# Feed-forward with ternary weights: a reordered first group, with the opening quantisation moved to the Vector engine

A Trainium2 kernel in raw Bass, reviewed for correctness before it was run.

## The reference

~~~python
import numpy as np
import jax
import jax.numpy as jnp
def _softmax(x, axis=-1):
    return jax.nn.softmax(x, axis=axis)
def _gelu(x):
    return jax.nn.gelu(x, approximate=True)
def _silu(x):
    return jax.nn.silu(x)
def _sigmoid(x):
    return jax.nn.sigmoid(x)
def _layernorm(x, axis=-1, eps=1e-05):
    m = jnp.mean(x, axis=axis, keepdims=True)
    v = jnp.var(x, axis=axis, keepdims=True)
    return (x - m) / jnp.sqrt(v + eps)
def _scatter_add(tgt, idx, src, axis=0):
    return tgt.at[idx].add(src)
def _segment_sum(src, seg, n):
    return jax.ops.segment_sum(src, seg, n)
kernel_name = 'mk_sandwich_d2_jaxref_r4_243eb2'
def setup_inputs(seed: int=0):
    np.random.seed(seed)
    _w = jnp.asarray
    def _L0_attn_setup():
        import jax, jax.numpy as jnp
        import numpy as np
        import math
        H = 512
        NH = 16
        HD = H // NH
        THETA = 10000.0
        def rotate_half(x):
            x1, x2 = (x[..., :HD // 2], x[..., HD // 2:])
            return jnp.concatenate((-x2, x1), axis=-1)
        def rope_tables(seq_len, dtype):
            inv_freq = 1.0 / THETA ** (np.arange(0, HD, 2, dtype=np.float32) / HD)
            t = np.arange(seq_len, dtype=np.float32)
            freqs = np.einsum('i,j->ij', t, inv_freq)
            emb = np.concatenate((freqs, freqs), axis=-1)
            return (jnp.asarray(np.cos(emb), dtype), jnp.asarray(np.sin(emb), dtype))
        key = jax.random.key(seed)
        ks = jax.random.split(key, 5)
        B, S = (2, 512)
        scale = 1.0 / math.sqrt(H)
        return {'hidden_states': jax.random.normal(ks[0], (B, S, H), jnp.float32), 'Wq': jax.random.normal(ks[1], (H, H), jnp.float32) * scale, 'Wk': jax.random.normal(ks[2], (H, H), jnp.float32) * scale, 'Wv': jax.random.normal(ks[3], (H, H), jnp.float32) * scale, 'Wo': jax.random.normal(ks[4], (H, H), jnp.float32) * scale}
    _L0_attn_in = _L0_attn_setup()
    def _L0_ffn_setup():
        import jax, jax.numpy as jnp
        import numpy as np
        DIM_IN = 512
        DIM_HIDDEN = 2048
        key = jax.random.key(seed)
        k_x, k_g, k_u, k_d = jax.random.split(key, 4)
        s_in = 1.0 / np.sqrt(DIM_IN)
        s_hid = 1.0 / np.sqrt(DIM_HIDDEN)
        x = jax.random.normal(k_x, (4, 512, DIM_IN), dtype=jnp.float32)
        w_gate = jax.random.uniform(k_g, (DIM_HIDDEN, DIM_IN), jnp.float32, -s_in, s_in)
        w_up = jax.random.uniform(k_u, (DIM_HIDDEN, DIM_IN), jnp.float32, -s_in, s_in)
        w_down = jax.random.uniform(k_d, (DIM_IN, DIM_HIDDEN), jnp.float32, -s_hid, s_hid)
        return {'x': x, 'w_gate': w_gate, 'w_up': w_up, 'w_down': w_down}
    _L0_ffn_in = _L0_ffn_setup()
    def _L1_attn_setup():
        import jax, jax.numpy as jnp
        import numpy as np
        EPS = 1e-06
        H, NOPE, ROPE, VD = (16, 128, 64, 128)
        QHD = NOPE + ROPE
        SCALE = QHD ** (-0.5)
        THETA = 10000.0
        def rmsnorm(x, w):
            x32 = x.astype(jnp.float32)
            var = jnp.mean(x32 * x32, axis=-1, keepdims=True)
            return (w * (x32 * jax.lax.rsqrt(var + EPS))).astype(x.dtype)
        def rope_cos_sin(seq_len):
            inv_freq = 1.0 / THETA ** (jnp.arange(0, ROPE, 2, dtype=jnp.float32) / ROPE)
            t = jnp.arange(seq_len, dtype=jnp.float32)
            freqs = jnp.outer(t, inv_freq)
            emb = jnp.concatenate([freqs, freqs], -1)
            return (jnp.cos(emb), jnp.sin(emb))
        def rotate_half(x):
            x1, x2 = (x[..., :x.shape[-1] // 2], x[..., x.shape[-1] // 2:])
            return jnp.concatenate([-x2, x1], axis=-1)
        key = jax.random.key(seed)
        ks = jax.random.split(key, 6)
        B, S, D = (2, 512, 512)
        return {'hidden_states': jax.random.normal(ks[0], (B, S, D), jnp.float32), 'q_a_w': jax.random.normal(ks[1], (384, D), jnp.float32) * 0.02, 'q_a_ln_w': jnp.ones((384,), jnp.float32), 'q_b_w': jax.random.normal(ks[2], (H * QHD, 384), jnp.float32) * 0.02, 'kv_a_w': jax.random.normal(ks[3], (128 + ROPE, D), jnp.float32) * 0.02, 'kv_a_ln_w': jnp.ones((128,), jnp.float32), 'kv_b_w': jax.random.normal(ks[4], (H * (NOPE + VD), 128), jnp.float32) * 0.02, 'o_w': jax.random.normal(ks[5], (D, H * VD), jnp.float32) * 0.02}
    _L1_attn_in = _L1_attn_setup()
    def _L1_ffn_setup():
        import jax, jax.numpy as jnp
        import numpy as np
        GROUP_SIZE = 64
        def ternary_quant(w_fp32, g=GROUP_SIZE):
            w = w_fp32.astype(jnp.bfloat16)
            w_g = w.reshape(-1, g)
            scale = jnp.clip(jnp.mean(jnp.abs(w_g), axis=-1, keepdims=True), 1e-08, None)
            q = jnp.clip(jnp.round(w_g / scale), -1, 1)
            w_hat = (q * scale).reshape(w.shape)
            return w + jax.lax.stop_gradient(w_hat - w)
        def rms_norm(x):
            eps = jnp.finfo(x.dtype).eps.astype(jnp.float32)
            xf = x.astype(jnp.float32)
            inv = jax.lax.rsqrt(jnp.mean(xf * xf, axis=-1, keepdims=True) + eps)
            return (xf * inv).astype(x.dtype)
        key = jax.random.key(seed)
        k1, k2, k3 = jax.random.split(key, 3)
        B, S, D = (2, 512, 512)
        H = 4 * D
        x = jax.random.normal(k1, (B, S, D), dtype=jnp.float32).astype(jnp.bfloat16)
        w_gate_up = jax.random.normal(k2, (2 * H, D), dtype=jnp.float32) * 0.02
        w_proj = jax.random.normal(k3, (D, H), dtype=jnp.float32) * 0.02
        return {'x': x, 'w_gate_up': w_gate_up, 'w_proj': w_proj}
    _L1_ffn_in = _L1_ffn_setup()
    _d = {'L0_attn_hidden_states': _L0_attn_in['hidden_states'], 'L0_attn_Wq': _L0_attn_in['Wq'], 'L0_attn_Wk': _L0_attn_in['Wk'], 'L0_attn_Wv': _L0_attn_in['Wv'], 'L0_attn_Wo': _L0_attn_in['Wo'], 'L0_ffn_w_gate': _L0_ffn_in['w_gate'], 'L0_ffn_w_up': _L0_ffn_in['w_up'], 'L0_ffn_w_down': _L0_ffn_in['w_down'], 'L1_attn_q_a_w': _L1_attn_in['q_a_w'], 'L1_attn_q_a_ln_w': _L1_attn_in['q_a_ln_w'], 'L1_attn_q_b_w': _L1_attn_in['q_b_w'], 'L1_attn_kv_a_w': _L1_attn_in['kv_a_w'], 'L1_attn_kv_a_ln_w': _L1_attn_in['kv_a_ln_w'], 'L1_attn_kv_b_w': _L1_attn_in['kv_b_w'], 'L1_attn_o_w': _L1_attn_in['o_w'], 'L1_ffn_w_gate_up': _L1_ffn_in['w_gate_up'], 'L1_ffn_w_proj': _L1_ffn_in['w_proj']}
    _x0 = _d['L0_attn_hidden_states']
    _d['L0_attn_hidden_states'] = jax.random.normal(jax.random.fold_in(jax.random.key(seed), 1), (2, 1024, 512), dtype=_x0.dtype)
    del _x0
    return _d
def reference(L0_attn_hidden_states, L0_attn_Wq, L0_attn_Wk, L0_attn_Wv, L0_attn_Wo, L0_ffn_w_gate, L0_ffn_w_up, L0_ffn_w_down, L1_attn_q_a_w, L1_attn_q_a_ln_w, L1_attn_q_b_w, L1_attn_kv_a_w, L1_attn_kv_a_ln_w, L1_attn_kv_b_w, L1_attn_o_w, L1_ffn_w_gate_up, L1_ffn_w_proj):
    def _L0_attn_ref(hidden_states, Wq, Wk, Wv, Wo):
        import jax, jax.numpy as jnp
        import numpy as np
        import math
        H = 512
        NH = 16
        HD = H // NH
        THETA = 10000.0
        def rotate_half(x):
            x1, x2 = (x[..., :HD // 2], x[..., HD // 2:])
            return jnp.concatenate((-x2, x1), axis=-1)
        def rope_tables(seq_len, dtype):
            inv_freq = 1.0 / THETA ** (np.arange(0, HD, 2, dtype=np.float32) / HD)
            t = np.arange(seq_len, dtype=np.float32)
            freqs = np.einsum('i,j->ij', t, inv_freq)
            emb = np.concatenate((freqs, freqs), axis=-1)
            return (jnp.asarray(np.cos(emb), dtype), jnp.asarray(np.sin(emb), dtype))
        B, S, _ = hidden_states.shape
        def proj(W):
            y = jnp.einsum('bsh,oh->bso', hidden_states, W)
            return y.reshape(B, S, NH, HD).transpose(0, 2, 1, 3)
        q, k, v = (proj(Wq), proj(Wk), proj(Wv))
        cos, sin = rope_tables(S, hidden_states.dtype)
        cos, sin = (cos[None, None], sin[None, None])
        q = q * cos + rotate_half(q) * sin
        k = k * cos + rotate_half(k) * sin
        scores = jnp.einsum('bhqd,bhkd->bhqk', q, k) / math.sqrt(HD)
        causal = jnp.triu(jnp.ones((S, S), bool), k=1)
        scores = jnp.where(causal, -jnp.inf, scores)
        attn = jax.nn.softmax(scores, axis=-1)
        out = jnp.einsum('bhqk,bhkd->bhqd', attn, v)
        out = out.transpose(0, 2, 1, 3).reshape(B, S, H)
        return jnp.einsum('bsh,oh->bso', out, Wo)
    def _L0_ffn_ref(x, w_gate, w_up, w_down):
        import jax, jax.numpy as jnp
        import numpy as np
        DIM_IN = 512
        DIM_HIDDEN = 2048
        gate = jnp.einsum('bsd,hd->bsh', x, w_gate)
        up = jnp.einsum('bsd,hd->bsh', x, w_up)
        gated = jax.nn.silu(gate) * up
        return jnp.einsum('bsh,dh->bsd', gated, w_down)
    def _L1_attn_ref(hidden_states, q_a_w, q_a_ln_w, q_b_w, kv_a_w, kv_a_ln_w, kv_b_w, o_w):
        import jax, jax.numpy as jnp
        import numpy as np
        EPS = 1e-06
        H, NOPE, ROPE, VD = (16, 128, 64, 128)
        QHD = NOPE + ROPE
        SCALE = QHD ** (-0.5)
        THETA = 10000.0
        def rmsnorm(x, w):
            x32 = x.astype(jnp.float32)
            var = jnp.mean(x32 * x32, axis=-1, keepdims=True)
            return (w * (x32 * jax.lax.rsqrt(var + EPS))).astype(x.dtype)
        def rope_cos_sin(seq_len):
            inv_freq = 1.0 / THETA ** (jnp.arange(0, ROPE, 2, dtype=jnp.float32) / ROPE)
            t = jnp.arange(seq_len, dtype=jnp.float32)
            freqs = jnp.outer(t, inv_freq)
            emb = jnp.concatenate([freqs, freqs], -1)
            return (jnp.cos(emb), jnp.sin(emb))
        def rotate_half(x):
            x1, x2 = (x[..., :x.shape[-1] // 2], x[..., x.shape[-1] // 2:])
            return jnp.concatenate([-x2, x1], axis=-1)
        B, S, D = hidden_states.shape
        q_a = hidden_states @ q_a_w.T
        q = rmsnorm(q_a, q_a_ln_w) @ q_b_w.T
        q = q.reshape(B, S, H, QHD).transpose(0, 2, 1, 3)
        q_nope, q_pe = (q[..., :NOPE], q[..., NOPE:])
        ckv_full = hidden_states @ kv_a_w.T
        ckv, k_pe_raw = (ckv_full[..., :128], ckv_full[..., 128:])
        kv = rmsnorm(ckv, kv_a_ln_w) @ kv_b_w.T
        kv = kv.reshape(B, S, H, NOPE + VD).transpose(0, 2, 1, 3)
        k_nope, v = (kv[..., :NOPE], kv[..., NOPE:])
        k_pe = k_pe_raw.reshape(B, 1, S, ROPE)
        cos, sin = rope_cos_sin(S)
        cos, sin = (cos[None, None], sin[None, None])
        q_pe = q_pe * cos + rotate_half(q_pe) * sin
        k_pe = k_pe * cos + rotate_half(k_pe) * sin
        query = jnp.concatenate([q_nope, q_pe], -1)
        key_s = jnp.concatenate([k_nope, jnp.broadcast_to(k_pe, (B, H, S, ROPE))], -1)
        scores = jnp.einsum('bhqd,bhkd->bhqk', query, key_s) * SCALE
        causal = jnp.tril(jnp.ones((S, S), bool))
        scores = jnp.where(causal[None, None], scores, -jnp.inf)
        probs = jax.nn.softmax(scores.astype(jnp.float32), axis=-1).astype(query.dtype)
        attn = jnp.einsum('bhqk,bhkd->bhqd', probs, v)
        attn = attn.transpose(0, 2, 1, 3).reshape(B, S, H * VD)
        return attn @ o_w.T
    def _L1_ffn_ref(x, w_gate_up, w_proj):
        import jax, jax.numpy as jnp
        import numpy as np
        GROUP_SIZE = 64
        def ternary_quant(w_fp32, g=GROUP_SIZE):
            w = w_fp32.astype(jnp.bfloat16)
            w_g = w.reshape(-1, g)
            scale = jnp.clip(jnp.mean(jnp.abs(w_g), axis=-1, keepdims=True), 1e-08, None)
            q = jnp.clip(jnp.round(w_g / scale), -1, 1)
            w_hat = (q * scale).reshape(w.shape)
            return w + jax.lax.stop_gradient(w_hat - w)
        def rms_norm(x):
            eps = jnp.finfo(x.dtype).eps.astype(jnp.float32)
            xf = x.astype(jnp.float32)
            inv = jax.lax.rsqrt(jnp.mean(xf * xf, axis=-1, keepdims=True) + eps)
            return (xf * inv).astype(x.dtype)
        wq_gu = ternary_quant(w_gate_up)
        gu = jnp.einsum('bsd,hd->bsh', x, wq_gu)
        gate, up = jnp.split(gu, 2, axis=-1)
        h = jax.nn.silu(gate) * up
        hn = rms_norm(h)
        wq_p = ternary_quant(w_proj)
        return jnp.einsum('bsh,dh->bsd', hn, wq_p)
    x = L0_attn_hidden_states
    x = x + _layernorm(_L0_attn_ref(_layernorm(x, axis=-1), L0_attn_Wq, L0_attn_Wk, L0_attn_Wv, L0_attn_Wo), axis=-1)
    x = x + _layernorm(_L0_ffn_ref(_layernorm(x, axis=-1), L0_ffn_w_gate, L0_ffn_w_up, L0_ffn_w_down), axis=-1)
    x = x + _layernorm(_L1_attn_ref(_layernorm(x, axis=-1), L1_attn_q_a_w, L1_attn_q_a_ln_w, L1_attn_q_b_w, L1_attn_kv_a_w, L1_attn_kv_a_ln_w, L1_attn_kv_b_w, L1_attn_o_w), axis=-1)
    x = x + _layernorm(_L1_ffn_ref(_layernorm(x, axis=-1), L1_ffn_w_gate_up, L1_ffn_w_proj), axis=-1)
    return x
_drawn_inputs = setup_inputs
def setup_inputs(seed=0):
    import zlib
    import numpy as np
    out = dict(_drawn_inputs(seed))
    spreads = {'L1_attn_q_a_ln_w': (1.0, 0.2), 'L1_attn_kv_a_ln_w': (1.0, 0.2)}
    factors = {}
    for name, (base, spread) in spreads.items():
        noise = np.random.default_rng([zlib.crc32(name.encode()), seed]).standard_normal(out[name].shape)
        drawn = base * np.exp(spread * noise) if base else spread * noise
        out[name] = jnp.asarray(drawn.astype(out[name].dtype))
    for name, factor in factors.items():
        out[name] = (out[name] * factor).astype(out[name].dtype)
    return out
~~~

## The kernel before

This version passed the check below.

Parts that the change does not touch are left out, as marked.

~~~python
from contextlib import ExitStack
import numpy as np
import concourse.bass as bass
from concourse import mybir
F32 = mybir.dt.float32
F32R = mybir.dt.float32r
BF16 = mybir.dt.bfloat16
ACT = mybir.ActivationFunctionType
ALU = mybir.AluOpType
AX = mybir.AxisListType
P = 128
D = 512
KT = D // P
B, S = 2, 1024
TB = S // P
NT = B * TB
SPAN = 512
QT = SPAN // P
EPS_LN = 1e-5
MASKED = -1e30
NH = 16
HD0 = D // NH
HALF0 = HD0 // 2
HID = 4 * D
HG = 256
NG = HID // HG
NOPE, ROPE, VD, LAT, QL = 128, 64, 128, 128, 384
QHD = NOPE + ROPE
HALF1 = ROPE // 2
EPS_RMS = 1e-6
SCALE0, SCALE1 = float(HD0) ** -0.5, float(QHD) ** -0.5
EPS_F32 = float(np.finfo(np.float32).eps)
GROUP = 64
THREE = [(0, 0), (0, 1), (1, 0)]
# ... lines 35 to 38 left out
class Mem:
    def __init__(self, nc, ctx, tag, sems):
        self.nc, self.ctx, self.tag, self.sems = nc, ctx, tag, sems
    def sb(self, name, shape, dt=F32):
        return self.ctx.enter_context(self.nc.sbuf_tensor(f"{self.tag}_{name}", shape, dt))
    def ps(self, name, shape, dt=F32):
        return self.ctx.enter_context(self.nc.psum_tensor(f"{self.tag}_{name}", shape, dt))
    def sem(self, name):
        handle = self.nc.alloc_semaphore(name=f"{self.tag}_{name}")
# ... lines 48 to 68 left out
def transpose_weights(nc, m, ident, jobs, loads):
    RING = 4
# ... lines 71 to 113 left out
def norm_transposed(nc, m, ident, src, tiles, xT_hl, loads=()):
    x = m.sb("x", [P, tiles, D])
    RING, LAG = 4, 2
# ... lines 117 to 193 left out
def residual(nc, m, tiles, src, dst, y_of, attn=None):
    RING, LAG = 4, 2
# ... lines 196 to 284 left out
def qkv_layer0(nc, m, batch, xT_hl, W_hl, rope, q, k, v):
# ... lines 286 to 292 left out
    with nc.Block() as block:
# ... lines 294 to 321 left out
        def _(pool):
            for t in range(TB):
                b, tt = batch, t
                for w, out in enumerate((q, k)):
                    pool.wait_ge(read[w], t + 1)
                    view = lambda x: x[:, t % 2, w, :].rearrange("p (g d) -> p g d", g=KT)
                    nc.gpsimd.tensor_tensor(out[:, b * KT:(b + 1) * KT, tt, :], view(direct), view(crossed),
                                            ALU.add).then_inc(rotated, 1)
        @block.scalar
        def _(act):
# ... lines 332 to 337 left out
GROUP_HEADS = 4
STEPS = 3 * QT
AHEAD = 2
RING0 = 4
MAX_PARTS = [(t, c) for t in range(TB) for c in range(0, (t + 1) * P, SPAN)]
M_AT = [0, 2, 2, 1, 1, 1, 2, 1, 1, 1, 0, 0]
# ... lines 344 to 415 left out
def each_head(eng, turns, per_turn, run):
    G = GROUP_HEADS
# ... lines 418 to 428 left out
def attention_layer0(nc, m, ident, ident_bf, mask, q, k, v, out):
    HB = 2 * GROUP_HEADS
    turns = B * NH // HB
    QW = 3 * HD0
    KW = QW + 2
    VW = 3 * HD0
# ... lines 435 to 479 left out
    def _(pe):
        pe.sem_inc(values_done, RING0)
        pe.wait_ge(rows_set, 4)
        def run(events, it):
            for kind, h, n, seen in events:
# ... lines 485 to 514 left out
                elif kind == "Z":
                    s, kt, c, diagonal = step_of(n)
                    if kt == 0:
                        pe.wait_ge(bank_free[s], (seen[1] if s else seen["first maxima"]) + 1)
                    pe.wait_ge(exp_done, seen["Z"] + 1)
                    last = pe.matmul(sbank[:, n % 2, c:SPAN], k_stack[0:KW, hp, kt * P:(kt + 1) * P],
# ... lines 521 to 537 left out
    def _(act):
# ... lines 539 to 542 left out
        def run(events, it):
            for kind, h, n, seen in events:
# ... lines 545 to 561 left out
                elif kind == "O":
                    act.wait_ge(values_done, seen["P"] + RING0 - (0 if isinstance(seen["P"], int) and seen["P"] == STEPS * B * NH else 1))
                    act.wait_ge(o_read, seen["O"])
                    j, group = h % GROUP_HEADS, h // GROUP_HEADS % 2
# ... lines 566 to 572 left out
    def _(dve):
        dve.wait_ge(ones_set, 1)
        for par in range(2):
            nc.vector.tensor_copy(k_stack[QW:KW, par, :], ones[QW:KW, :].to_broadcast([2, S])).then_inc(rows_set, 1)
        nc.vector.tensor_copy(v_stage[:, :, :, 2 * HD0:VW].rearrange("p a t c -> p (a t) c"),
                              ones[:, :, None].to_broadcast([P, 2 * TB, HD0])).then_inc(rows_set, 1)
        dve.sem_inc(max_done, 2)
        dve.sem_inc(o_read, 1)
        def run(events, it):
            for kind, h, n, seen in events:
                hp = h % 2
                if kind == "M":
                    t, c = MAX_PARTS[n]
                    dve.wait_ge(max_full, seen["M"] + 1)
                    nc.vector.tensor_reduce(negmax[:, hp, n:n + 1], mbank[:, n % 2, 0:min(SPAN, (t + 1) * P - c)],
                                            AX.X, ALU.max, negate=True).then_inc(max_done, 1)
                elif kind == "E":
                    step = head_of(it, h) * 3 + n
# ... lines 591 to 600 left out
                    nc.vector.tensor_tensor(negmax_hl[:, hp, n, :, 1], span, f32(negmax_hl[:, hp, n, :, 0]),
                                            ALU.subtract).then_inc(max_split, 1)
                elif kind == "L" and not by_pool(n):
                    _, _, c, _ = step_of(n)
                    r = n % RING0
                    dve.wait_ge(exp_done, seen["L"] + 3)
                    nc.vector.tensor_tensor(probs_hl[:, r, 1, c:SPAN], probs[:, r, c:SPAN],
                                            f32(probs_hl[:, r, 0, c:SPAN]), ALU.subtract).then_inc(low_done[0], 1)
                elif kind == "C" and n % 2:
                    dve.wait_ge(bank_full[1], seen[1])
                    nc.vector.tensor_copy(k_stack[0:QW, hp, n // 2 * SPAN:(n // 2 + 1) * SPAN], xbank[0:QW, 1, :]
                                          ).then_inc(bank_free[1], 1)
                elif kind == "O":
# ... lines 614 to 616 left out
                    nc.vector.tensor_tensor(dst.rearrange("p o t -> p (o t)"), obank[0:HD0, n, :], o_low_rows[:, n, :],
                                            ALU.add).then_inc(o_read, 1)
                elif kind == "I":
                    dve.wait_ge(o_high, seen["O"])
                    part = sum_rows[:, (h // GROUP_HEADS - 1) % 2].rearrange("p s t -> p (s t)")[:, n * P:(n + 1) * P]
                    nc.vector.reciprocal(part, part).then_inc(inverse_done, 1)
        each_head(dve, turns, HB, run)
    @block.gpsimd
    def _(pool):
# ... lines 626 to 631 left out
        def split(dst, x, high_at, low_at, count):
            w = x.shape[-1]
            for i in high_at:
                nc.gpsimd.tensor_tensor(dst[:, :, i * w:(i + 1) * w], x, ones[:, :, None].to_broadcast([P, TB, w]),
                                        ALU.mult).then_inc(copied, 1)
            pool_wait(copied, count + len(high_at))
            return nc.gpsimd.tensor_tensor(dst[:, :, low_at * w:(low_at + 1) * w], x, f32(dst[:, :, 0:w]), ALU.subtract)
        def run(events, it):
            for kind, h, n, seen in events:
# ... lines 641 to 655 left out
                elif kind == "L" and by_pool(n):
# ... lines 657 to 659 left out
                    nc.gpsimd.tensor_tensor(probs_hl[:, r, 1, c:SPAN], probs[:, r, c:SPAN],
                                            f32(probs_hl[:, r, 0, c:SPAN]), ALU.subtract).then_inc(low_done[1], 1)
                elif kind == "Q":
                    pool_wait(inverse_done, seen["I"])
                    rows = out[:, bass.ds(group_of(it, h - GROUP_HEADS), 1), n * SPAN:(n + 1) * SPAN]
                    rows = rows.rearrange("p o t -> p (o t)")
                    nc.gpsimd.tensor_tensor(rows, rows, sum_rows[:, (h // GROUP_HEADS - 1) % 2, n, :],
                                            ALU.mult).then_inc(o_done, 1)
        each_head(pool, turns, HB, run)
        pool.wait_ge(o_done, 2 * B * NH // GROUP_HEADS + 1)
SCORES_AT = [[[0], [1, 2], [3], []], [[0, 1], [], [2], [], [3], [], [], []]]
OUTPUTS_AT = [[[], [], [0, 1], [2, 3]], [[0], [1], [2], [3], [], [], [], []]]
# ... lines 672 to 708 left out
WORK = 3
def numbered(events, before):
    seen, uses, sources = dict(before), 0, {}
    for kind, h, s, n in events:
# ... lines 713 to 721 left out
        seen[kind] = seen[kind] + 1
def each_turn(eng, turns, units, run):
    first, body = first_events(), [e for u in range(1, units + 1) for e in unit_events(u, None)]
    kinds, slots = "STRPGXOY", range(WORK)
# ... lines 726 to 735 left out
def attention_layer1(nc, m, ident, ident_bf, mask, src, out):
    HB = 2
    units = 2 * HB
    turns = NH // HB
    RPT = 3
    S_AHEAD = 2
# ... lines 742 to 897 left out
    def _(dve):
# ... lines 899 to 903 left out
        def run(events, it):
            for kind, h, s, n, seen in events:
                hp, slot = h % 2, seen.get("slot")
                row_slot = (hp * 2 + s) * QT + n
                if kind == "S":
                    _, wide = tile_of(s, n)
                    dve.wait_ge(scores_full, seen["S"] + 1)
                    nc.vector.tensor_reduce(row[:, 0, row_slot:row_slot + 1], scores[:, n % S_AHEAD, 0:wide * P],
                                            AX.X, ALU.max, negate=True).then_inc(max_done, 1)
                elif kind == "R":
                    dve.wait_ge(exp_done, seen["R"] + 1 + S_AHEAD)
                    nc.vector.reciprocal(row[:, 2, row_slot:row_slot + 1], row[:, 1, row_slot:row_slot + 1]
                                         ).then_inc(inverse_done, 1)
                elif kind == "T":
                    c = max(0, n - QT * s) * P
                    r = ring(n, s)
                    dve.wait_ge(turned_high, seen["T"] + 1)
                    nc.vector.tensor_tensor(pT_hl[:, r, 1, c:SPAN], work[:, slot, c:SPAN], f32(pT_hl[:, r, 0, c:SPAN]),
                                            ALU.subtract).then_inc(work_free[slot], 1)
                elif kind == "X" and n < 2:
                    cols = slice(n * SPAN, (n + 1) * SPAN)
                    dve.wait_ge(x_high, 2 * head_of(it, h) + n + 1)
                    nc.vector.tensor_tensor(qa_hl[:, hp, 1, cols], work[:, slot, :], f32(qa_hl[:, hp, 0, cols]),
                                            ALU.subtract).then_inc(work_free[slot], 1)
                elif kind == "X" and n == 3:
                    dve.wait_ge(work_full[slot], seen[slot] + 1)
                    nc.vector.tensor_copy(q_stack[:, hp, SPAN:S], work[:, slot, :]).then_inc(work_free[slot], 1)
                elif kind == "Y":
                    dve.wait_ge(work_full[slot], seen[slot] + 1)
                    dve.wait_ge(inverse_done, seen["Y"] + 1)
                    t = QT * s + n
                    nc.vector.scalar_tensor_tensor(out=out[:, t, :], in0=work[:, slot, :],
                                                   scalar=row[:, 2, row_slot:row_slot + 1], in1=out[:, t, :],
                                                   op0=ALU.mult, op1=ALU.add).then_inc(work_free[slot], 1)
                elif kind == "O":
                    dve.wait_ge(o_high, seen["O"] + 1)
                    nc.vector.tensor_tensor(oT_hl[:, s, 1, :], obank[:, :], f32(oT_hl[:, s, 0, :]),
                                            ALU.subtract).then_inc(o_read, 1)
        each_turn(dve, turns, units, run)
        for i in range(WORK):
            dve.wait_ge(work_free[i], 24 * NH // WORK + 1)
    @block.gpsimd
    def _(pool):
        nc.gpsimd.memset(ones[:, :], 1.0).then_inc(ones_set, 1)
        pool.wait_ge(ones_set, 1)
        def pool_wait(sem, value):
            wait(pool, sem, value)
            pool.sem_inc(passed, 1)
        def run(events, it):
            for kind, h, s, n, seen in events:
                if kind == "G":
                    for i in range(WORK):
                        pool_wait(work_full[i], seen[i])
                    x = src["qpe"][:, :, bass.ds(head_of(it, h) * ROPE, ROPE)]
                    nc.gpsimd.tensor_tensor(q_stage[:, :, 0:ROPE], x, ones[:, :, None].to_broadcast([P, TB, ROPE]),
                                            ALU.mult).then_inc(copied, 1)
                    pool_wait(copied, seen["G"] + 1)
                    nc.gpsimd.tensor_tensor(q_stage[:, :, ROPE:2 * ROPE], x, f32(q_stage[:, :, 0:ROPE]), ALU.subtract
                                            ).then_inc(staged, 1)
        each_turn(pool, turns, units, run)
HT = HG // P
SPANS = NT // QT
WBANKS = 3 * HT
def group_events(half, turn_next=True, quantise_after=False, first=False, last=False):
    ev = []
    banks = iter([("W", half, i, 0) for i in range(WBANKS)] if turn_next else [])
    for sp in range(SPANS):
        for ht in range(HT):
            ev.append(("H", half, sp, ht))
            if sp >= 1:
                ev += [e for e in [next(banks, None)] if e]
            if quantise_after and sp < 3:
                ev.append(("AL"[ht], half, sp, 0))
            before = (half, sp - 1) if sp else (1 - half, SPANS - 1)
            if sp or not first:
                ev += [("D", *before, t) for t in range(ht * QT // HT, (ht + 1) * QT // HT)]
            ev.append(("K", half, sp, ht))
    return ev + ([("D", half, SPANS - 1, t) for t in range(QT)] if last else [])
def each_group(eng, ternary, run):
    kinds = "HKDWAL"
    quantised = lambda half: [(k, half, i, 0) for i in range(3) for k in "AL"] if ternary else []
    opening = quantised(0) + [("W", 1, i, 0) for i in range(WBANKS)] + quantised(1)
    first = group_events(0, quantise_after=ternary, first=True) + group_events(1, quantise_after=ternary)
    body = group_events(0, quantise_after=ternary) + group_events(1, quantise_after=ternary)
    tail = group_events(0) + group_events(1, turn_next=False, last=True)
    count = lambda ev: {k: sum(e[0] == k for e in ev) for k in kinds}
    at = {k: 0 for k in kinds}
    for events, turn in ((opening, None), (first, 0)):
        run(numbered(events, at), turn)
        at = {k: at[k] + count(events)[k] for k in kinds}
    per = count(body)
    with eng.Fori(1, NG // 2 - 1) as it:
        run(numbered(body, {k: at[k] + (it - 1) * per[k] for k in kinds}), it)
    done = NG // 2 - 1
    run(numbered(tail, {k: at[k] + (done - 1) * per[k] for k in kinds}), done)
def feed_forward(nc, m, ident, xT_hl, acc, gate, up, down, ternary=None):
    PARTS = 1 if ternary is not None else 2
    pairs = [(0, 0), (1, 0)] if ternary is not None else [(0, 0), (1, 0), (0, 1)]
    WC = KT * HG
    raw = m.sb("raw", [P, 2, 3, WC])
    wT = m.sb("wT", [P, 2, PARTS, 3, WC], F32R)
    silu = m.sb("silu", [P, HT, SPAN])
    hid = m.sb("hid", [P, HT, SPAN])
    h_hl = m.sb("h_hl", [P, 2, HT, 2, SPAN], F32R)
    gbank = m.ps("gbank", [P, HT, SPAN])
    ubank = m.ps("ubank", [P, HT, SPAN])
    ybank = m.ps("ybank", [P, 2, SPAN])
    if ternary is None:
        wbank, turned_src, turn_ident = m.ps("wbank", [P, 2, SPAN]), raw, ident
    else:
        ident_bf, squares = ternary
        NGR = WC // GROUP
# ... lines 1016 to 1035 left out
    hid_done = m.sem("hid_done")
    h_high = m.sem("h_high")
    h_low = m.sem("h_low")
    y_full = m.sem("y_full")
    y_read = m.sem("y_read")
    squared, sq_added = m.sem("squared"), m.sem("sq_added")
    cast_done = m.sem("cast_done")
    q_step = m.sem("q_step")
    inverse_done = m.sem("inverse_done")
    ratio_done = m.sem("ratio_done")
    lower_done, level_done = m.sem("lower_done"), m.sem("level_done")
    l_step = m.sem("l_step")
    quant_done = m.sem("quant_done")
    def blocks(half, i):
        w, sub = divmod(i, HT)
        if w < 2:
            tile = turned_src[:, half, w, :].rearrange("p (h d) -> p h d", h=HT)
            return [tile[:, sub, c * P:(c + 1) * P] for c in range(KT)]
        tile = turned_src[:, half, 2, :].rearrange("p (o c) -> p o c", o=KT)
        return [tile[:, o, sub * P:(sub + 1) * P] for o in range(KT)]
    def turned_to(half, part, i):
        w, sub = divmod(i, HT)
        if w < 2:
            return wT[:, half, part, w, :].rearrange("p (c h) -> p c h", c=KT)[:, :, sub * P:(sub + 1) * P]
        return wT[:, half, part, 2, sub * D:(sub + 1) * D].rearrange("p (c h) -> p c h", c=KT)
    def bank_view(i):
        return wbank[:, i % 2, 0:SPAN].rearrange("p (c h) -> p c h", c=KT)
    block = m.ctx.enter_context(nc.Block())
    @block.sync
    def _(sp):
        def load(g, half, again):
            if again and ternary is None:
                sp.wait_ge(w_full, WBANKS * (g - 1))
            elif again:
                sp.wait_ge(cast_done, 3 * (g - 1))
            for w, src in ((0, gate), (1, up)):
                sp.dma_start(raw[:, half, w, :].rearrange("p (h d) -> p h d", h=HT),
                             src[bass.ds(g * HG, HG), :].rearrange("(h p) d -> p h d", p=P)
                             ).then_inc(loaded[half], 16)
            sp.dma_start(raw[:, half, 2, :].rearrange("p (o c) -> p o c", o=KT),
                         down[:, bass.ds(g * HG, HG)].rearrange("(o p) c -> p o c", p=P)
                         ).then_inc(loaded[half], 16)
        load(0, 0, False)
        load(1, 1, False)
        with sp.Fori(1, NG // 2) as i:
            for half in range(2):
                load(2 * i + half, half, True)
    def load_count(it, half):
        return 48 if it is None else 48 * (it + 1 + half)
    @block.tensor
    def _(pe):
        pe.sem_inc(y_full, 1)
        def run(events, it):
            for kind, half, a, b, seen in events:
                if kind == "W":
                    to = 1 - half
                    if a == 0 and ternary is None:
                        pe.wait_ge(loaded[to], load_count(it, half))
                    elif a == 0:
                        pe.wait_ge(quant_done, 4 if it is None else 3 * (2 * it + half + 2) + 1)
                    pe.wait_ge(w_read, seen["W"] + 1)
                    for c, blk in enumerate(blocks(to, a)):
                        last = pe.transpose(wbank[:, a % 2, c * P:(c + 1) * P], blk, turn_ident[:, :])
                    last.then_inc(w_full, 1)
                elif kind == "H":
                    if a == 0 and b == 0:
# ... lines 1102 to 1110 left out
                elif kind == "D":
                    if b == 0:
                        pe.wait_ge(h_low, seen["K"] + HT)
                    pe.wait_ge(y_read, seen["D"] + 1)
                    steps = [(ht, ha, wa) for ht in range(HT) for ha, wa in pairs]
                    for n, (ht, ha, wa) in enumerate(steps):
                        last = pe.matmul(ybank[:, b % 2, :], h_hl[:, a % 2, ht, ha, b * P:(b + 1) * P],
                                         wT[:, half, wa, 2, ht * D:(ht + 1) * D],
                                         start=(n == 0), stop=(n == len(steps) - 1))
                    last.then_inc(y_full, 1)
        each_group(pe, ternary is not None, run)
    @block.scalar
    def _(act):
        if ternary is not None:
            act.sem_inc(w_read, 2)
        def run(events, it):
            for kind, half, a, b, seen in events:
                if kind == "W":
                    act.wait_ge(w_full, seen["W"] + 1)
                    nc.scalar.copy(turned_to(1 - half, 0, a), bank_view(a)
                                   ).then_inc(w_high if ternary is None else w_read, 1)
                elif kind == "H":
                    act.wait_ge(g_full, seen["H"] + 1)
                    nc.scalar.activation(silu[:, b, :], gbank[:, b, :], ACT.Silu).then_inc(silu_done, 1)
                elif kind == "K":
                    act.wait_ge(hid_done, seen["K"] + 1 + HT)
                    if ternary is not None:
                        act.wait_ge(sq_added, seen["K"] + 1)
                        nc.scalar.activation(sq[:, :], hid[:, b, :], ACT.Square).then_inc(squared, 1)
                    wait(act, y_full, seen["D"] + 1 - (b + 1) * QT // HT)
                    nc.scalar.copy(h_hl[:, a % 2, b, 0, :], hid[:, b, :]).then_inc(h_high, 1)
                elif kind == "A":
                    act.wait_ge(loaded[half], 48 if it is None else 48 * (it + 2))
                    act.wait_ge(quant_done, seen["A"] + 1)
                    nc.scalar.copy(wb[:, :], raw[:, half, a, :]).then_inc(cast_done, 1)
        each_group(act, ternary is not None, run)
    @block.vector
    def _(dve):
        if ternary is None:
            dve.sem_inc(w_read, 2)
        else:
            dve.sem_inc(h_low, HT)
        dve.sem_inc(hid_done, HT)
        dve.sem_inc(y_read, 2)
        dve.wait_ge(zeroed, 1)
        def run(events, it):
            for kind, half, a, b, seen in events:
                if kind == "W" and ternary is None:
                    dve.wait_ge(w_high, seen["W"] + 1)
                    nc.vector.tensor_tensor(turned_to(1 - half, 1, a), bank_view(a), f32(turned_to(1 - half, 0, a)),
                                            ALU.subtract).then_inc(w_read, 1)
                elif kind == "H":
                    dve.wait_ge(silu_done, seen["H"] + 1)
                    dve.wait_ge(u_full, seen["H"] + 1)
                    dve.wait_ge(h_low, seen["H"] + 1)
                    nc.vector.tensor_tensor(hid[:, b, :], silu[:, b, :], ubank[:, b, :], ALU.mult
                                            ).then_inc(hid_done, 1)
                elif kind == "K" and ternary is not None:
                    dve.wait_ge(h_high, seen["K"] + 1)
                    nc.vector.tensor_tensor(h_hl[:, a % 2, b, 1, :], hid[:, b, :], f32(h_hl[:, a % 2, b, 0, :]),
                                            ALU.subtract).then_inc(h_low, 1)
                elif kind == "D":
                    dve.wait_ge(y_full, seen["D"] + 1 + 1)
                    y = acc[:, a * QT + b, :]
                    nc.vector.tensor_tensor(y, y, ybank[:, b % 2, :], ALU.add).then_inc(y_read, 1)
                elif kind == "A":
                    dve.wait_ge(cast_done, seen["A"] + 1)
                    nc.vector.tensor_reduce(total[:, :], wb[:, :].rearrange("p (n g) -> p n g", g=GROUP), AX.X,
                                            ALU.add, apply_absolute_value=True).then_inc(q_step, 1)
                    dve.wait_ge(q_step, 3 * seen["A"] + 1)
                    nc.vector.tensor_scalar(mean[:, :], total[:, :], 1.0 / GROUP, None, ALU.mult).then_inc(q_step, 1)
                    dve.wait_ge(q_step, 3 * seen["A"] + 2)
                    nc.vector.tensor_scalar(scale[:, :], mean[:, :], 1e-8, None, ALU.max).then_inc(q_step, 1)
                    dve.wait_ge(q_step, 3 * seen["A"] + 3)
                    nc.vector.reciprocal(inverse[:, :], scale[:, :]).then_inc(inverse_done, 1)
                elif kind == "L":
                    dve.wait_ge(ratio_done, seen["L"] + 1)
                    nc.vector.tensor_scalar(lower[:, :], ratio[:, :], -0.5, None, ALU.is_lt).then_inc(lower_done, 1)
                    dve.wait_ge(lower_done, seen["L"] + 1)
                    nc.vector.scalar_tensor_tensor(out=level[:, :], in0=ratio[:, :], scalar=0.5, in1=lower[:, :],
                                                   op0=ALU.is_gt, op1=ALU.subtract).then_inc(level_done, 1)
        each_group(dve, ternary is not None, run)
        dve.wait_ge(y_read, NG * NT + 2)
    @block.gpsimd
    def _(pool):
        if ternary is None:
            pool.sem_inc(h_low, HT)
        else:
            pool.sem_inc(quant_done, 1)
            pool.sem_inc(sq_added, 1)
            nc.gpsimd.memset(squares[:, :], 0.0).then_inc(squared, 1)
            pool.wait_ge(squared, 1)
        nc.gpsimd.memset(acc[:, :, :], 0.0).then_inc(zeroed, 1)
        def run(events, it):
            for kind, half, a, b, seen in events:
                if kind == "K" and ternary is not None:
                    pool.wait_ge(squared, seen["K"] + 2)
                    tok = slice(a * SPAN, (a + 1) * SPAN)
                    nc.gpsimd.tensor_tensor(squares[:, tok], squares[:, tok], sq[:, :], ALU.add).then_inc(sq_added, 1)
                elif kind == "K":
                    pool.wait_ge(h_high, seen["K"] + 1)
                    nc.gpsimd.tensor_tensor(h_hl[:, a % 2, b, 1, :], hid[:, b, :], f32(h_hl[:, a % 2, b, 0, :]),
                                            ALU.subtract).then_inc(h_low, 1)
                elif kind == "A":
                    pool.wait_ge(inverse_done, seen["A"] + 1)
                    view = lambda x: x[:, :].rearrange("p (n g) -> p n g", g=GROUP)
                    nc.gpsimd.tensor_tensor(view(ratio), view(wb), inverse[:, :, None].to_broadcast([P, NGR, GROUP]),
                                            ALU.mult).then_inc(ratio_done, 1)
                elif kind == "L":
                    pool.wait_ge(level_done, seen["L"] + 1)
                    view = lambda x: x[:, :].rearrange("p (n g) -> p n g", g=GROUP)
                    nc.gpsimd.tensor_tensor(view(ratio), view(level), scale[:, :, None].to_broadcast([P, NGR, GROUP]),
                                            ALU.mult).then_inc(l_step, 1)
                    pool.wait_ge(l_step, 2 * seen["L"] + 1)
                    nc.gpsimd.tensor_tensor(diff[:, :], ratio[:, :], wb[:, :], ALU.subtract).then_inc(l_step, 1)
                    pool.wait_ge(l_step, 2 * seen["L"] + 2)
                    if it is not None:
                        pool.wait_ge(w_full, WBANKS * (2 * it + half + 1))
                    nc.gpsimd.tensor_tensor(quant[:, half, a, :], wb[:, :], diff[:, :], ALU.add
                                            ).then_inc(quant_done, 1)
        each_group(pool, ternary is not None, run)
def scale_rows(nc, m, squares, acc):
    ones = m.sb("ones", [P, 1])
    eps = m.sb("eps", [P, 1])
    root = m.sb("root", [P, NT])
    inv = m.sb("inv", [P, NT])
    bank = m.ps("bank", [P, NT])
    ready, summed, rooted, inverted, scaled = (m.sem(x) for x in ("ready", "summed", "rooted", "inverted", "scaled"))
    with nc.Block() as block:
        @block.vector
        def _(dve):
            nc.vector.memset(ones[:, :], 1.0).then_inc(ready, 1)
            nc.vector.memset(eps[:, :], EPS_F32).then_inc(ready, 1)
            dve.wait_ge(rooted, 1)
            nc.vector.reciprocal(inv[:, :], root[:, :]).then_inc(inverted, 1)
            dve.wait_ge(inverted, 1)
            for t in range(NT):
                nc.vector.tensor_scalar(acc[:, t, :], acc[:, t, :], inv[:, t:t + 1], None, ALU.mult).then_inc(scaled, 1)
            dve.wait_ge(scaled, NT)
        @block.tensor
        def _(pe):
            pe.wait_ge(ready, 2)
            for t in range(NT):
                last = pe.matmul(bank[:, t:t + 1], squares[:, t * P:(t + 1) * P], ones[:, :], start=True, stop=True)
            last.then_inc(summed, 1)
        @block.scalar
        def _(act):
            act.wait_ge(ready, 2)
            act.wait_ge(summed, 1)
            nc.scalar.activation(root[:, :], bank[:, :], ACT.Sqrt, bias=eps[:, 0:1], scale=1.0 / HID).then_inc(rooted, 1)
def absorbed_weights(nc, m, q_nope, k_b, v_b, owT, wabs_dram, wov_dram, stores):
    wabs = m.sb("wabs", [P, 2, 2, 3, LAT], F32R)
# ... lines 1263 to 1268 left out
    with nc.Block() as block:
        @block.tensor
        def _(pe):
            for h in range(NH):
# ... lines 1273 to 1276 left out
                last.then_inc(full, 1)
                pe.matmul(vbank[:, h % 2, :], v_b[:, h, :], owT[:, h, :], start=True, stop=True).then_inc(full, 1)
        def pieces(h):
            par = h % 2
# ... lines 1281 to 1283 left out
        def _(act):
            for h in range(NH):
                wait(act, stored[h % 2], 32 * (h // 2))
                for n, scale, src, hi, lo in pieces(h):
                    act.wait_ge(full, n + 1)
                    nc.scalar.activation(hi, src, ACT.Copy, scale=scale).then_inc(high, 1)
        @block.vector
        def _(dve):
            for h in range(NH):
                for n, scale, src, hi, lo in pieces(h):
                    dve.wait_ge(high, n + 1)
                    nc.vector.scalar_tensor_tensor(out=lo, in0=src, scalar=scale, in1=f32(hi), op0=ALU.mult,
                                                   op1=ALU.subtract).then_inc(low, 1)
        @block.sync
        def _(sp):
# ... lines 1299 to 1308 left out
def latent_operands(nc, m, ident, xT_hl, waT, wpT, norm_w, rope, out):
    WA = QL + LAT + ROPE
    HW = WA // 2
# ... lines 1312 to 1333 left out
    with nc.Block() as block:
# ... lines 1335 to 1371 left out
        def _(act):
            act.wait_ge(eps_set, 1)
            for i in range(TB + 1):
                if i < TB:
# ... lines 1376 to 1387 left out
                    for n, size in enumerate((QL, LAT)):
                        nc.scalar.activation(root[:, t % 2, n:n + 1], sums[:, t % 2, n:n + 1], ACT.Sqrt,
                                             bias=eps[:, 0:1], scale=1.0 / size).then_inc(root_done, 1)
                if i >= 1:
                    t = i - 1
# ... lines 1393 to 1399 left out
        def _(dve):
            nc.vector.memset(eps[:, :], EPS_RMS).then_inc(eps_set, 1)
            for i in range(TB + 2):
                if i < TB:
# ... lines 1404 to 1408 left out
                    nc.vector.tensor_tensor(k_parts[:, par, 0, :].rearrange("p (j d) -> p j d", j=2), key,
                                            cos[:, 1, t, None, :].to_broadcast([P, 2, HALF1]), ALU.mult).then_inc(k_mul, 1)
                    for j in range(2):
                        nc.vector.tensor_tensor(k_parts[:, par, 1, j * HALF1:(j + 1) * HALF1], key[:, 1 - j, :],
                                                sin[:, 1, t, j, :], ALU.mult).then_inc(k_mul, 1)
                    dve.wait_ge(root_done, 2 * t + 2)
                    nc.vector.reciprocal(inv[:, par, :], root[:, par, :]).then_inc(inv_done, 1)
# ... lines 1416 to 1418 left out
                    for n, (a, b) in enumerate(((0, QL), (QL, QL + LAT))):
                        nc.vector.scalar_tensor_tensor(out=normed[:, par, a:b], in0=down[:, par, a:b],
                                                       scalar=inv[:, par, n:n + 1], in1=norm_w[:, a:b],
                                                       op0=ALU.mult, op1=ALU.mult).then_inc(norm_done, 1)
                if 0 <= i - 1 < TB:
                    t = i - 1
                    tok = slice(t * P, (t + 1) * P)
                    dve.wait_ge(t_high, 2 * t + 2)
                    nc.vector.tensor_tensor(qT_hl[:, 1, :, tok], tbank[:, 0:QL].rearrange("p (j t) -> p j t", j=3),
                                            f32(qT_hl[:, 0, :, tok]), ALU.subtract).then_inc(t_low, 1)
                    nc.vector.tensor_tensor(kT_hl[:, 1, tok], tbank[:, QL:QL + P], f32(kT_hl[:, 0, tok]),
                                            ALU.subtract).then_inc(t_low, 1)
                if i >= 2:
                    t = i - 2
# ... lines 1433 to 1445 left out
        def _(pool):
            for i in range(TB + 2):
                if i < TB:
# ... lines 1449 to 1451 left out
                    nc.gpsimd.tensor_tensor(k_parts[:, par, 2, :], k_parts[:, par, 0, :], k_parts[:, par, 1, :],
                                            ALU.add).then_inc(k_sum, 1)
                    pool.wait_ge(k_sum, t + 1)
                    wait(pool, k_full, t - 1)
# ... lines 1456 to 1459 left out
                    nc.gpsimd.tensor_tensor(k_stage[:, par, 1, 0:ROPE], k_parts[:, par, 2, :],
                                            f32(k_stage[:, par, 0, 0:ROPE]), ALU.subtract).then_inc(k_high, 1)
                    pool.wait_ge(k_high, 3 * t + 3)
                    nc.gpsimd.tensor_tensor(k_stage[:, par, 1, ROPE:2 * ROPE], k_parts[:, par, 2, :],
                                            f32(k_stage[:, par, 0, 0:ROPE]), ALU.subtract).then_inc(k_staged, 1)
                    pool.wait_ge(norm_done, 2 * t + 2)
                    nc.gpsimd.tensor_copy(v_hl[:, 0, t, :], normed[:, par, QL:QL + LAT]).then_inc(v_high, 1)
                    pool.wait_ge(v_high, t + 1)
                    nc.gpsimd.tensor_tensor(v_hl[:, 1, t, :], normed[:, par, QL:QL + LAT], f32(v_hl[:, 0, t, :]),
                                            ALU.subtract).then_inc(v_low, 1)
                if i >= 2:
                    t = i - 2
# ... lines 1472 to 1474 left out
def two_layers(nc, a, out, stop=99):
# ... lines 1476 to 1485 left out
    def dram(name, shape, dt=F32):
        return nc.dram_tensor(name, shape, dt, kind="Internal").ap()
# ... lines 1488 to 1631 left out
_INS = ['L0_attn_hidden_states', 'L0_attn_Wq', 'L0_attn_Wk', 'L0_attn_Wv', 'L0_attn_Wo', 'L0_ffn_w_gate',
        'L0_ffn_w_up', 'L0_ffn_w_down', 'L1_attn_q_a_w', 'L1_attn_q_a_ln_w', 'L1_attn_q_b_w', 'L1_attn_kv_a_w',
        'L1_attn_kv_a_ln_w', 'L1_attn_kv_b_w', 'L1_attn_o_w', 'L1_ffn_w_gate_up', 'L1_ffn_w_proj']
def rotary_tables(width, scale):
    freq = (1.0 / 10000.0 ** (np.arange(0, width, 2, dtype=np.float32) / width)).astype(np.float32)
    angle = np.outer(np.arange(S, dtype=np.float32), freq).astype(np.float32)
# ... lines 1638 to 1640 left out
def kernel(**inputs):
# ... lines 1642 to 1648 left out
    aps = {n: nc.dram_tensor(f"in_{n}", x.shape, mybir.dt.from_np(x.dtype), kind="ExternalInput").ap()
           for n, x in host.items()}
    out = nc.dram_tensor("out_0", (B, S, D), F32, kind="ExternalOutput").ap()
# ... lines 1652 to 1655 left out
~~~

## The change

The second layer's feed-forward quantises its weights in groups, and the two initial groups used to be quantised in the opening. The change leaves only group 0 in the opening and spreads group 1's quantisation, its transposes and group 2's quantisation over the eight steps of the first group. After ACT's cast, the quantisations of the two initial loads run wholly on the Vector engine, marked by `True` in the event's last field. Later ones keep the Vector/GpSimd split through the shared helpers `make_ratio` and `make_quantised`.

~~~diff
--- before.py
+++ after.py
@@ -972,19 +972,34 @@
             ev.append(("H", half, sp, ht))
             if sp >= 1:
                 ev += [e for e in [next(banks, None)] if e]
             if quantise_after and sp < 3:
-                ev.append(("AL"[ht], half, sp, 0))
+                ev.append(("AL"[ht], half, sp, False))
             before = (half, sp - 1) if sp else (1 - half, SPANS - 1)
             if sp or not first:
                 ev += [("D", *before, t) for t in range(ht * QT // HT, (ht + 1) * QT // HT)]
             ev.append(("K", half, sp, ht))
     return ev + ([("D", half, SPANS - 1, t) for t in range(QT)] if last else [])
+def quantised(half):
+    return [(k, half, w, True) for w in range(3) for k in "AL"]
+def first_ternary_group():
+    after = lambda w: [("A", 0, w, False), ("L", 0, w, False)]
+    turn = lambda *banks: [("W", 0, i, 0) for i in banks]
+    second = quantised(1)
+    beside = [second[0:2], second[2:4], second[4:6], after(0), turn(0, 1), turn(2, 3) + after(1), turn(4, 5), after(2)]
+    ev = []
+    for sp in range(SPANS):
+        for ht in range(HT):
+            ev += [("H", 0, sp, ht)] + beside[sp * HT + ht]
+            if sp:
+                ev += [("D", 0, sp - 1, t) for t in range(ht * QT // HT, (ht + 1) * QT // HT)]
+            ev.append(("K", 0, sp, ht))
+    return ev
 def each_group(eng, ternary, run):
     kinds = "HKDWAL"
-    quantised = lambda half: [(k, half, i, 0) for i in range(3) for k in "AL"] if ternary else []
-    opening = quantised(0) + [("W", 1, i, 0) for i in range(WBANKS)] + quantised(1)
-    first = group_events(0, quantise_after=ternary, first=True) + group_events(1, quantise_after=ternary)
+    opening = (quantised(0) if ternary else []) + [("W", 1, i, 0) for i in range(WBANKS)]
+    first = first_ternary_group() if ternary else group_events(0, first=True)
+    first += group_events(1, quantise_after=ternary)
     body = group_events(0, quantise_after=ternary) + group_events(1, quantise_after=ternary)
     tail = group_events(0) + group_events(1, turn_next=False, last=True)
     count = lambda ev: {k: sum(e[0] == k for e in ev) for k in kinds}
     at = {k: 0 for k in kinds}
@@ -1059,8 +1074,23 @@
             return wT[:, half, part, w, :].rearrange("p (c h) -> p c h", c=KT)[:, :, sub * P:(sub + 1) * P]
         return wT[:, half, part, 2, sub * D:(sub + 1) * D].rearrange("p (c h) -> p c h", c=KT)
     def bank_view(i):
         return wbank[:, i % 2, 0:SPAN].rearrange("p (c h) -> p c h", c=KT)
+    in_groups = lambda x: x[:, :].rearrange("p (n g) -> p n g", g=GROUP)
+    def make_ratio(eng, ops, done):
+        eng.wait_ge(inverse_done, done + 1)
+        ops.tensor_tensor(in_groups(ratio), in_groups(wb), inverse[:, :, None].to_broadcast([P, NGR, GROUP]),
+                          ALU.mult).then_inc(ratio_done, 1)
+    def make_quantised(eng, ops, half, w, done, turned=None):
+        eng.wait_ge(level_done, done + 1)
+        ops.tensor_tensor(in_groups(ratio), in_groups(level), scale[:, :, None].to_broadcast([P, NGR, GROUP]),
+                          ALU.mult).then_inc(l_step, 1)
+        eng.wait_ge(l_step, 2 * done + 1)
+        ops.tensor_tensor(diff[:, :], ratio[:, :], wb[:, :], ALU.subtract).then_inc(l_step, 1)
+        eng.wait_ge(l_step, 2 * done + 2)
+        if turned is not None:
+            eng.wait_ge(w_full, turned)
+        ops.tensor_tensor(quant[:, half, w, :], wb[:, :], diff[:, :], ALU.add).then_inc(quant_done, 1)
     block = m.ctx.enter_context(nc.Block())
     @block.sync
     def _(sp):
         def load(g, half, again):
@@ -1139,9 +1169,9 @@
                         nc.scalar.activation(sq[:, :], hid[:, b, :], ACT.Square).then_inc(squared, 1)
                     wait(act, y_full, seen["D"] + 1 - (b + 1) * QT // HT)
                     nc.scalar.copy(h_hl[:, a % 2, b, 0, :], hid[:, b, :]).then_inc(h_high, 1)
                 elif kind == "A":
-                    act.wait_ge(loaded[half], 48 if it is None else 48 * (it + 2))
+                    act.wait_ge(loaded[half], 48 if b else 48 * (it + 2))
                     act.wait_ge(quant_done, seen["A"] + 1)
                     nc.scalar.copy(wb[:, :], raw[:, half, a, :]).then_inc(cast_done, 1)
         each_group(act, ternary is not None, run)
     @block.vector
@@ -1182,14 +1212,18 @@
                     dve.wait_ge(q_step, 3 * seen["A"] + 2)
                     nc.vector.tensor_scalar(scale[:, :], mean[:, :], 1e-8, None, ALU.max).then_inc(q_step, 1)
                     dve.wait_ge(q_step, 3 * seen["A"] + 3)
                     nc.vector.reciprocal(inverse[:, :], scale[:, :]).then_inc(inverse_done, 1)
+                    if b:
+                        make_ratio(dve, nc.vector, seen["A"])
                 elif kind == "L":
                     dve.wait_ge(ratio_done, seen["L"] + 1)
                     nc.vector.tensor_scalar(lower[:, :], ratio[:, :], -0.5, None, ALU.is_lt).then_inc(lower_done, 1)
                     dve.wait_ge(lower_done, seen["L"] + 1)
                     nc.vector.scalar_tensor_tensor(out=level[:, :], in0=ratio[:, :], scalar=0.5, in1=lower[:, :],
                                                    op0=ALU.is_gt, op1=ALU.subtract).then_inc(level_done, 1)
+                    if b:
+                        make_quantised(dve, nc.vector, half, a, seen["L"])
         each_group(dve, ternary is not None, run)
         dve.wait_ge(y_read, NG * NT + 2)
     @block.gpsimd
     def _(pool):
@@ -1210,25 +1244,13 @@
                 elif kind == "K":
                     pool.wait_ge(h_high, seen["K"] + 1)
                     nc.gpsimd.tensor_tensor(h_hl[:, a % 2, b, 1, :], hid[:, b, :], f32(h_hl[:, a % 2, b, 0, :]),
                                             ALU.subtract).then_inc(h_low, 1)
-                elif kind == "A":
-                    pool.wait_ge(inverse_done, seen["A"] + 1)
-                    view = lambda x: x[:, :].rearrange("p (n g) -> p n g", g=GROUP)
-                    nc.gpsimd.tensor_tensor(view(ratio), view(wb), inverse[:, :, None].to_broadcast([P, NGR, GROUP]),
-                                            ALU.mult).then_inc(ratio_done, 1)
-                elif kind == "L":
-                    pool.wait_ge(level_done, seen["L"] + 1)
-                    view = lambda x: x[:, :].rearrange("p (n g) -> p n g", g=GROUP)
-                    nc.gpsimd.tensor_tensor(view(ratio), view(level), scale[:, :, None].to_broadcast([P, NGR, GROUP]),
-                                            ALU.mult).then_inc(l_step, 1)
-                    pool.wait_ge(l_step, 2 * seen["L"] + 1)
-                    nc.gpsimd.tensor_tensor(diff[:, :], ratio[:, :], wb[:, :], ALU.subtract).then_inc(l_step, 1)
-                    pool.wait_ge(l_step, 2 * seen["L"] + 2)
-                    if it is not None:
-                        pool.wait_ge(w_full, WBANKS * (2 * it + half + 1))
-                    nc.gpsimd.tensor_tensor(quant[:, half, a, :], wb[:, :], diff[:, :], ALU.add
-                                            ).then_inc(quant_done, 1)
+                elif kind == "A" and not b:
+                    make_ratio(pool, nc.gpsimd, seen["A"])
+                elif kind == "L" and not b:
+                    turned = WBANKS * (2 * it + half + 1)
+                    make_quantised(pool, nc.gpsimd, half, a, seen["L"], turned)
         each_group(pool, ternary is not None, run)
 def scale_rows(nc, m, squares, acc):
     ones = m.sb("ones", [P, 1])
     eps = m.sb("eps", [P, 1])
~~~

## The check

The check is the build for the chip, then a run in the instruction-level simulator with its race detector on. The run must end, and the outputs must be finite and agree with the reference within bounds. The ways it can end:

A. it passes
B. a data race: two accesses to the same memory (SBUF, PSUM or DRAM) that nothing orders, a PSUM bank conflict among them
C. a semaphore race: a wait that different increments can meet, or an increment or clear that is not ordered with a wait and can change what the wait sees
D. deadlock or hang: instructions wait on each other for ever, whether the build finds the cycle, the simulator stops, or the run times out
E. NaN or inf turns up in an output or on the way
F. wrong values: finite, but they differ from the reference by more than the check allows
G. a read of memory that was never written or still holds another tile's data, or an access out of bounds
H. the build refuses the kernel: no space, an operand or instruction that the hardware rules do not allow, or a check of the builder such as low-precision accumulation
I. the chip stops the program with an error

## The review, before the run

**Event counts.** The old opening plus first pair held 12 A, 12 L and 18 W. The new one holds 3 A, 3 L and 6 W in the opening. `first_ternary_group` adds 6, 6 and 6, and `group_events(1, ...)` adds 3, 3 and 6. The totals match, so `at` is unchanged when the loop begins. A/L order is also unchanged (half 0, half 1, half 0, half 1), so each quantisation keeps its number. `beside` has 8 entries for SPANS*HT = 8 steps. H, D and K keep their places, so the `y_full`, `h_low`, `hid_done` and `sq_added` arithmetic is unaffected.

**Semaphores now raised by two engines** (`ratio_done`, `l_step`, `quant_done`). This place deserves the least trust.
- `quant_done` starts at 1 from GpSimd. ACT's first cast waits for that 1, and DVE's first increment follows the cast. DVE takes it to 7.
- ACT's seventh cast waits `quant_done` >= 6+1. DVE's seventh `inverse_done` follows that cast, and GpSimd's first `ratio_done` waits `inverse_done` >= 7.
- GpSimd's first `l_step` waits `level_done` >= 7. By then DVE has itself waited for `l_step` 12.
- Increments from the two engines are therefore totally ordered, and no wait can be met by the wrong one.

**Same-engine hazards on DVE.** Program order alone would not make these dependencies safe.
- `ratio` waits `inverse_done`, `lower` waits `ratio_done`, and `level` waits `lower_done`.
- The scale multiply waits `level_done`, which also covers overwriting `ratio` after both of its readers.
- `diff` waits `l_step` 2n+1 and `quant` waits 2n+2.
- The next `wb`, and a reused `diff`, come after `quant_done`, then ACT's cast, then `cast_done`.
- `scale`, `inverse` and `level` are rewritten only after their last readers were waited for.

**`quant` and the transposes.** Opening W waits `quant_done` >= 4 (1+3). W in group 0 waits 3*2+1 = 7, which steps 0 to 2 supply before W0 at step 4. Group 1's W waits 10, met by `after(0..2)`. GpSimd overwrites `quant[:, 0]` after `w_full` >= 6, the opening transposes. It overwrites `quant[:, 1]` after 12. The `True` path needs no `w_full` wait because those are first writes of each half.

**`raw` loads.** The third load waits `cast_done` >= 3 and the fourth waits >= 6, matching the casts of halves 0 and 1. `48 if b else 48 * (it + 2)` gives 48 for initial loads and 96 for the next. `it` is never None when b is False.

**Deadlock.**
- Step 3 puts A and L side by side. DVE's L waits for GpSimd's ratio. GpSimd gets there after K of step 2, whose Square ACT issued before its step-3 cast.
- GpSimd's L then needs only `level_done` and `w_full` 6.
- ACT's K at step 4 needs `sq_added` 5, from GpSimd's K at step 3, which is reachable.
- W0 and W1 together need `w_read` 7 and 8; the opening leaves 8. W2 needs 9, from ACT's W0 copy one step earlier.
- Casts at steps 5 and 7 need `quant_done` 8 and 9, from GpSimd's L at steps 3 and 5.
- No cycle was found.

**PSUM.** Back-to-back transposes through two `wbank` slots already occurred in the opening, against the same ACT copy. `wT[:, 1]` is first written here, before any reader. Its total W count before group 1's H is still 12.

**Operands and numerics.** The same `tensor_tensor` shapes, with the same broadcast, move from GpSimd to DVE. All are full-partition SBUF operands, so no quadrant mismatch arises, and broadcast inputs on DVE are used elsewhere. The Trainium skill page on VectorE performance modes gives fp32 internal compute, so no value should change. The buffers' dtypes are declared in omitted lines, which leaves a small risk of a build refusal.

**Non-ternary path.** `group_events(0, first=True)` plus `group_events(1, quantise_after=False)` is the old list. The helpers' ternary-only names are never evaluated there.

Chances: A 93%, B 1.5%, C 1.5%, D 1.5%, E 0.3%, F 1%, G 0.4%, H 0.7%, I 0.1%.
Forecast: A.

## The result

The version passed the check.

## Which parts matter

Each of these was run through the same check:

- the change without its part at lines 1143 to 1143 (from `act.wait_ge(loaded[half], 48 if it is None else 48 * (it + 2))`) of the kernel before: deadlocked ("DeadlockException: Deadlock detected! / simulate(): machine quiescent with 22 timeline(s) still parked — deadlock: /   core 0 I-20427: parked on SemWait { wait: SyncWait { sync_type: semaphore, id: 125, ant_name: Some("f1f_h_low"), wait_mode: sem_ge_imm, wait_value: Some(4), wait_reg: None }, receive_overhead_ns: 12 }")
- the change without its part at lines 1192 to 1230 (from `each_group(dve, ternary is not None, run)`) of the kernel before: failed with a data race ("RaceCondition: Single-core race (core 0) / WRITE(f1f_ratio) without proper synchronization with prior op WRITE(f1f_ratio) which is DVE instruction #3393, but this WRITE is only synchronized with DVE instructions through #3392. / Prior Instruction I-22591 : DVE TensorTensor wait:S[f1f_inverse_done]>=1 out=[dt.bfloat16@f1f_ratio_set:[[1024, 128], [1, 1024]]] in=[dt.bfloat16@f1f_wb_set:[[1024, 128], [1, 1024]], dt.float32@f1f_inverse_set:[[16, 128], [1, 16], [0, 64]]] op=AluOpType.mult  update:S[f1f_ratio_done]++1")

## Why

The totals per event kind are unchanged, so the counters entering the loop are the old ones. The risk lies in who performs each quantisation and what each wait counts.

**One writer per quantisation.** For an initial load the last field is `True`. DVE then runs `if b: make_ratio(dve, nc.vector, seen["A"])`, and GpSimd skips it through `elif kind == "A" and not b:`. The second run restored GpSimd's old code and dropped DVE's `make_quantised`, but kept DVE's `make_ratio`. Both engines then wrote `ratio` after the same `inverse_done`. The detector reported `WRITE(f1f_ratio)` against a DVE TensorTensor waiting `S[f1f_inverse_done]>=1`, with ordering only "through #3392", one instruction short of that write. So `inverse_done` does not order two writers of `ratio`; the `b` split leaves one writer per quantisation.

**The load count.** Group 1's weights are now cast inside the first group, where `it` is 0 rather than None. The old expression `48 if it is None else 48 * (it + 2)` would ask for 96 on `loaded[1]`.
- ACT's waiter is the fourth cast, in step 0 of the first group, after three casts in the opening.
- The second 48 come from `load(3, 1, True)`. In SP's order it follows load 2 and waits `cast_done` >= 3*(3-1) = 6.
- `cast_done` stands at 3 and cannot grow, because ACT is at its fourth cast. ACT and SP wait for each other.

The first run deadlocked. Its printed line, `f1f_h_low` >= 4, fits a consequence. DVE stops at A in step 0 on `cast_done` >= 4, before its first K. `h_low` therefore stays at 2, while PE reaches its first D, which asks for 2+2. The message names no engine, so that reading is by count. The line `48 if b else 48 * (it + 2)` asks for 48 for both initial loads; with `it` 0 it asks for 96 for load 2, which waits for `cast_done` 3, and later for load 3, by which time `cast_done` has passed 6.

**No `w_full` wait for group 1.** DVE passes no `turned`, so `make_quantised` skips that wait. With the loop's formula, group 1 would wait for 6*(0+1+1) = 12. DVE's L is in step 0; PE's W events that raise `w_full` from 6 to 12 are in steps 4 to 6, and the first of them waits `quant_done` >= 7, which DVE's three L events supply. That would be a cycle (not run). Nothing is lost, because no transpose has yet read `quant[:, 1]`.

**Semaphores raised by two engines.** `quant_done` is 1 from GpSimd, then 7 after DVE's six quantisations. ACT's seventh cast waits for 7, DVE's seventh `inverse_done` follows that cast, and GpSimd's first ratio waits for it. No GpSimd increment of `ratio_done`, `l_step` or `quant_done` can overtake a DVE one. Dropping ACT's `quant_done` wait would remove the link through `quant_done` (not run); DVE's own waits on `ratio_done` and `l_step` would remain.

**Order within DVE.** The helpers keep `wait_ge(l_step, 2 * done + 1)` and `+ 2` between dependent operations, and `level_done` before `ratio` is rewritten. Program order alone does not make such a read safe, as the Trainium skill's VectorE page says.

**Operands.** The second run's message shows bf16 `ratio` and `wb` with an fp32 broadcast `inverse`. The passing run shows the build accepts this on DVE.

The evidence does not settle what the other edits do alone, such as the exact slots in `beside`. No timing is shown either.

## On a chip

The simulator's agreement leaves open whether DVE and GpSimd round the bf16 `ratio` alike on silicon, where `is_gt` 0.5 and `is_lt` -0.5 pick the level. The skill's pages give fp32 compute on VectorE and on GpSimd's ordinary elementwise path, but nothing shown states how either rounds a bf16 output.

## The review in hindsight

The forecast was right. The deciding step was the total order over the shared semaphores: "GpSimd's first `ratio_done` waits `inverse_done` >= 7", reached through ACT's cast and `quant_done` 7. It named this as the least trusted place, and the second run's race was indeed over two engines on `ratio`, one of the buffers that handover protects.

Two places were thinner than the runs deserve. The review said that `48 if b else 48 * (it + 2)` "gives 48 for initial loads and 96 for the next", which is correct. It did not work out that 96 for group 1 would close a cycle with SP's `cast_done` >= 6, though it had listed that very wait under raw loads. It also took the single writer for granted: the `if b` on DVE and `not b` on GpSimd are never quoted as the guards that keep the engines apart. Both were safe, so neither gap changed the outcome.

## What to carry to other kernels

When work moves from a prologue into a loop's first trip, re-evaluate every wait that depended on the trip being None, as the `loaded` wait here did: a threshold one load too high deadlocks if that load waits for the work being held back. When an operation moves between engines, check that the old engine's branch is excluded for exactly those events. A semaphore that lets both engines start does not order their writes to each other.
